# A change to a kernel

A Trainium2 kernel in raw Bass. Each change is traced through the code before it is run; then its result is given, and at the end why.

## The inputs

The reference program's inputs, by name, type and shape:

~~~text
x: float32 [4, 512, 256]
ctx_1024: float32 [4, 512, 256]
L0_ffn_rms_w: float32 [256]
L0_ffn_gate_w: float32 [8, 256]
L0_ffn_W1: float32 [8, 256, 1024]
L0_ffn_b1: float32 [8, 1024]
L0_ffn_W2: float32 [8, 1024, 256]
L0_ffn_b2: float32 [8, 256]
L1_xattn_Wq: float32 [256, 256]
L1_xattn_bq: float32 [256]
L1_xattn_Wk: float32 [256, 256]
L1_xattn_bk: float32 [256]
L1_xattn_Wv: float32 [256, 256]
L1_xattn_bv: float32 [256]
L1_xattn_Wo: float32 [256, 256]
L1_xattn_bo: float32 [256]
L1_ffn_gate_w: float32 [256, 8]
L1_ffn_w1: float32 [8, 256, 1024]
L1_ffn_w2: float32 [8, 1024, 256]
~~~

## The kernel

This version passes the check below. Parts that the changes do not touch are left out, as marked.

~~~python
from contextlib import ExitStack
import concourse.bass as bass
from concourse import mybir
ALU = mybir.AluOpType
ACT = mybir.ActivationFunctionType
AX = mybir.AxisListType
F32 = mybir.dt.float32
F32R = mybir.dt.float32r
BF16 = mybir.dt.bfloat16
I32 = mybir.dt.int32
U32 = mybir.dt.uint32
P = 128
B, T, D = 4, 512, 256
H, HD = 16, 16
E, F = 8, 1024
NT = B * T // P
TB = T // P
DC = D // P
FC = F // P
HG = 4
NG = H // HG
SLOTS = B * NG
STEPS = SLOTS * TB
VW = 32
PAIR = 2
HALF_P = P // 2
QK_ROWS = 3 * HD
BIAS_ROWS = 4
MAX_ROWS = 2 * PAIR
AHEAD = 8
SEL_TILES = B * T // P + E - 1
CAP = 2 * T // E
LN_EPS = 1e-5
RMS_EPS = 1e-6
RSQRT_MAGIC = float(0x5F3759DF)
W0_COLS = DC * F + FC * D + FC + D
class Counter:
    def __init__(self, eng, sem):
        self.eng, self.sem, self.n = eng, sem, 0
    def link(self, ins):
        self.n += 1
        ins.then_inc(self.sem, 1)
        self.eng.wait_ge(self.sem, self.n)
def wait_from(eng, sem, value):
    if not isinstance(value, int) or value > 0:
        eng.wait_ge(sem, value)
def turns(eng, n, body):
    body(0)
    with eng.Fori(1, n) as it:
        body(it)
def rsqrt(dve, chain, y, x, tmp, scale, eps):
    v, u = tmp
    chain.link(dve.tensor_scalar(v, x, scale, eps, ALU.mult, ALU.add))
    chain.link(dve.tensor_scalar(u.bitcast(I32), v.bitcast(I32), 1, None, ALU.logical_shift_right))
    chain.link(dve.tensor_scalar(y.bitcast(I32), u.bitcast(I32), -1.0, RSQRT_MAGIC, ALU.mult, ALU.add))
    for _ in range(3):
        chain.link(dve.tensor_tensor(u, y, y, ALU.mult))
        chain.link(dve.scalar_tensor_tensor(u, u, -0.5, v, ALU.mult, ALU.mult))
        chain.link(dve.scalar_tensor_tensor(y, u, 1.5, y, ALU.add, ALU.mult))
# ... lines 60 to 66 left out
    def put(job, t, pos=1):
        for n in range(n_pieces.get(job[0], 1)):
            pieces.setdefault((t, pos), []).append((job, n))
            if n + 1 < n_pieces.get(job[0], 1):
                t, pos = (t, 1) if pos == 0 else (t + 1, 0)
        ended.setdefault((t, pos), []).append(job)
# ... lines 73 to 75 left out
        first = [("q", 0), ("q", 1)]
# ... lines 77 to 80 left out
        first = [("qt", 0), ("qt", 1), ("q", 0), ("q", 1)]
# ... lines 82 to 97 left out
    index = {}
    for job in first + [job for t in steps for pos in range(2) for job, n in pieces.get((t, pos), []) if n == 0]:
        index[job] = len(index)
# ... lines 101 to 103 left out
def ring_schedule():
    place, owner = {}, []
    for t in range(-AHEAD, STEPS):
        for half in range(2):
            for kind, n in (("s", 2 * t + half), ("m", 2 * (t + AHEAD) + half)):
                if 0 <= n < 2 * STEPS:
                    place[kind, n] = len(owner)
                    owner.append((kind, n))
    return place, owner
def attention(nc, m, layer, dram):
    first, pieces, ended, steps, index, q_at = attention_schedule(layer)
# ... lines 115 to 117 left out
    M_ROWS = QK_ROWS + n_bias
    S_ROWS = M_ROWS + MAX_ROWS
    NV = 2 if layer == 0 else B
    with ExitStack() as ctx:
        def sb(name, shape, dt):
            return ctx.enter_context(nc.sbuf_tensor(f"a{layer}_{name}", shape, dt))
        def sem(name):
            return m.ctx.enter_context(nc.semaphore(f"a{layer}_{name}"))
        ka = sb("ka", [P, 2, NG, PAIR, T], F32R)
        qa = sb("qa", [P, 2, NG, PAIR, T], F32R)
# ... lines 128 to 159 left out
            att_t = sb("att_t", [P, DC, T], F32)
        x_in = [sem(f"x_in{b}") for b in range(B)]
        if layer == 0:
            consts_in = sem("consts_in")
            ctx_in = [sem(f"ctx_in{i}") for i in range(2)]
            k_ready = sem("k_ready")
            k_first = sem("k_first")
            k_stored = sem("k_stored")
        else:
            k_loaded = [[sem(f"k_loaded{i}{part}") for part in range(2)] for i in range(2)]
            v_full = sem("v_full")
            bo_full = sem("bo_full")
            bo_ready = sem("bo_ready")
        rows_in = sem("rows_in")
        vaug_set = sem("vaug_set")
        q_ready = sem("q_ready")
        q_first = sem("q_first")
        q_stored = [sem(f"q_stored{i}") for i in range(2)]
        loaded = [sem(f"loaded{i}") for i in range(2)]
        stats_done = sem("stats_done")
        xn_ready = sem("xn_ready")
        misc_full = sem("misc_full")
        misc_free = sem("misc_free")
        mx_full = sem("mx_full")
        mx_read = sem("mx_read")
        neg_ready = sem("neg_ready")
        max_in = [sem(f"max_in{i}") for i in range(2)]
        st_full = sem("st_full")
        exp_done = sem("exp_done")
        v_ready = sem("v_ready")
        pv_done = sem("pv_done")
        out_copied = sem("out_copied")
        att_added = sem("att_added")
        dve_chain = sem("dve_chain")
        pool_chain = sem("pool_chain")
        x = m.x
        misc = m.ps_misc
        ring = m.ps_ring
        n_const = 2
        n_ctx = 2
        n_rows = 6 if layer == 0 else 2
        k_scr = dram["k_scr"]
        q_scr = dram["q_scr"]
        channels = "(c p) t -> p c t"
        def unit(kind, n):
            r = 2 * (place[kind, n] % 3)
            return ring[:, r:r + 2]
        def bank(job):
            return ring[:, index[job]] if layer == 1 and job in first else misc
        def groups(b, part):
            cut = 1 if b == 0 else 2
            return (0, cut) if part == 0 else (cut, NG)
        def store_keys(eng, b):
            for r, part in enumerate((0, 0, 1)):
                eng.dma_start(k_scr[b, r].rearrange(channels, p=P), kst[:, part].bitcast(F32)).then_inc(k_stored if b else k_first, 16)
        def store_queries(eng, i):
            b, j = i // 2, i % 2
            for r, part in enumerate((0, 1, 0)):
                eng.dma_start(q_scr[b, r, :, 2 * j * P:2 * (j + 1) * P].rearrange(channels, p=P), qst[:, j, part].bitcast(F32)).then_inc(q_stored[j] if b else q_first, 16)
        def keys_free(eng, b):
            if b == 1:
                eng.wait_ge(k_first, 48)
            elif b >= 2:
                eng.wait_ge(k_stored, 48 * (b - 1))
        def split_keys(eng, chain, b):
            keys_free(eng, b)
            chain.link(eng.tensor_copy(kst[:, 0], kf[:]))
            eng.tensor_tensor(kst[:, 1], kf[:], kst[:, 0].bitcast(F32), ALU.subtract).then_inc(k_ready, 1)
        def rotated_keys(eng, chain, b):
            eng.wait_ge(ctx_in[b % 2], 16 * n_ctx * (b // 2 + 1))
            if b:
                eng.wait_ge(k_ready, b)
            eng.tensor_tensor(kf[:], ctx_t[:, b % 2], cos_t[:].unsqueeze(1).to_broadcast([P, DC, T]), ALU.mult)
            eng.tensor_tensor(kf2[:, 0], ctx_t[:, b % 2, 1], sin_t[:], ALU.mult)
            chain.link(eng.tensor_tensor(kf2[:, 1], ctx_t[:, b % 2, 0], sin_t[:], ALU.mult))
            eng.tensor_tensor(kf[:, 0], kf[:, 0], kf2[:, 0], ALU.subtract)
            chain.link(eng.tensor_tensor(kf[:, 1], kf[:, 1], kf2[:, 1], ALU.add))
            split_keys(eng, chain, b)
        def split_queries(eng, chain, i):
            eng.wait_ge(misc_free, index["q", i] + 1)
            j = i % 2
            q = qx[:, j]
            if layer == 0:
                cos, sin = (z[:, 2 * P * j:2 * P * (j + 1)] for z in (cos_t, sin_t))
                eng.tensor_tensor(turn_a[:, j], q, cos.unsqueeze(1).to_broadcast([P, DC, 2 * P]), ALU.mult)
                eng.tensor_tensor(turn_b[:, j, 0], q[:, 1], sin, ALU.mult)
                chain.link(eng.tensor_tensor(turn_b[:, j, 1], q[:, 0], sin, ALU.mult))
                eng.tensor_tensor(q[:, 0], turn_a[:, j, 0], turn_b[:, j, 0], ALU.subtract)
                chain.link(eng.tensor_tensor(q[:, 1], turn_a[:, j, 1], turn_b[:, j, 1], ALU.add))
            if 2 <= i < 4:
                eng.wait_ge(q_first, 96)
            elif i >= 4:
                eng.wait_ge(q_stored[j], 48 * (i // 2 - 1))
            chain.link(eng.tensor_copy(qst[:, j, 0], q))
            eng.tensor_tensor(qst[:, j, 1], q, qst[:, j, 0].bitcast(F32), ALU.subtract).then_inc(q_ready, 1)
        with nc.Block() as block:
            @block.sync
            def _(sp):
                def load_ctx(b):
                    if b >= 2:
                        sp.wait_ge(k_ready, b - 1)
                        sp.wait_ge(v_ready, b - 1)
                    sp.dma_start(ctx_t[:, b % 2], dram["ctx_t"][b].rearrange("p (c t) -> p c t", c=DC)).then_inc(ctx_in[b % 2], 16)
                    sp.dma_start(ctx_v[:, b % 2], dram["ctx"][b].rearrange("p (j d) -> p j d", j=TB)).then_inc(ctx_in[b % 2], 16)
                def load_x(b):
                    sp.dma_start(x[:, TB * b:TB * (b + 1)], dram["x"][b].rearrange("p (j d) -> p j d", j=TB)).then_inc(x_in[b], 16)
                def load_y(b):
                    y = probs[:].rearrange("p a h t -> p (a h t)")[:, TB * D * b:TB * D * (b + 1)].rearrange("p (j d) -> p j d", j=TB)
                    sp.dma_start(y, dram["ys"][T * b:T * (b + 1)].rearrange("(j p) d -> p j d", p=P)).then_inc(x_in[b], 16)
                def rows_in_place(dst, scr, b, part, par):
                    g0, g1 = groups(b, part)
                    rows = slice(par * HALF_P, par * HALF_P + QK_ROWS)
                    cols = slice((par * HG * PAIR + PAIR * g0) * T, (par * HG * PAIR + PAIR * g1) * T)
                    return sp.dma_start(dst[rows, b % 2, g0:g1].rearrange("r g p t -> r (g p t)").bitcast(F32),
                                        scr[b].rearrange("r (d h) t -> (r d) (h t)", d=HD)[:, cols])
                def load_keys(b, part):
                    for par in range(2):
                        rows_in_place(ka, k_scr, b, part, par).then_inc(k_loaded[b % 2][part], 16)
                def load(b, part):
                    if part == 0:
                        if b == 0:
                            if layer == 0:
                                sp.wait_ge(k_first, 48)
                            sp.wait_ge(q_first, 96)
                        else:
                            if layer == 0:
                                sp.wait_ge(k_stored, 48 * b)
                            for j in range(2):
                                sp.wait_ge(q_stored[j], 48 * b)
                        if b >= 2:
                            sp.wait_ge(st_full, 8 * NG * (b - 1))
                    elif b >= 2:
                        sp.wait_ge(mx_full, 8 * (NG * (b - 1) + groups(b, part)[0]) + 1)
                    if layer == 1 and b >= 2:
                        load_keys(b, part)
                    for par in range(2):
                        rows_in_place(qa, q_scr, b, part, par).then_inc(loaded[part], 16)
                        if layer == 0:
                            rows_in_place(ka, k_scr, b, part, par).then_inc(loaded[part], 16)
                def load_max(s):
                    b, g = s // NG, s % NG
                    sp.wait_ge(misc_free, index["m", s] + 1)
                    if b >= 2:
                        sp.wait_ge(st_full, 8 * (s - 2 * NG + 1))
                    for par in range(2):
                        rows = slice(par * HALF_P + M_ROWS, par * HALF_P + S_ROWS)
                        sp.dma_start(qa[rows, b % 2, g].bitcast(F32),
                                     max_t[MAX_ROWS * par:MAX_ROWS * (par + 1), s % 2].bitcast(F32).unsqueeze(1).to_broadcast([MAX_ROWS, PAIR, T])).then_inc(max_in[s % 2], 16)
                if layer == 0:
                    load_x(0)
                    sp.dma_start(m.ident[:], dram["ident"]).then_inc(m.ident_in, 16)
                    sp.dma_start(ctx_t[:, 0], dram["ctx_t"][0].rearrange("p (c t) -> p c t", c=DC)).then_inc(ctx_in[0], 16)
                    sp.dma_start(cos_t[:], dram["cos_t"]).then_inc(consts_in, 16)
                    sp.dma_start(sin_t[:], dram["sin_t"]).then_inc(consts_in, 16)
                    sp.dma_start(ctx_v[:, 0], dram["ctx"][0].rearrange("p (j d) -> p j d", j=TB)).then_inc(ctx_in[0], 16)
                    for b in range(1, B):
                        load_x(b)
                    load_ctx(1)
                else:
                    load_y(0)
                    load_y(1)
                    load_keys(0, 0)
                    load_y(2)
                    load_y(3)
                    load_keys(0, 1)
                if layer == 0:
                    sp.wait_ge(k_ready, 1)
                    store_keys(sp, 0)
                sp.wait_ge(q_ready, 2)
                for i in range(2):
                    store_queries(sp, i)
                for part in range(2):
                    load(0, part)
                if layer == 1:
                    for part in range(2):
                        load_keys(1, part)
                for t in steps:
                    for b in range(1, B):
                        if layer == 0 and b >= 2 and t == 16 * b - 38:
                            load_ctx(b)
                    for job in ended.get((t, 1), []):
                        if job[0] == "m":
                            load_max(job[1])
                    for b in range(1, B):
                        for part in range(2):
                            if t == 16 * b - 15 + 4 * part:
                                load(b, part)
            @block.gpsimd
            def _(pool):
                chain = Counter(pool, pool_chain)
                pool.memset(vaug[:, :, :, :, HD:HD + 1], 1.0)
                pool.memset(vaug[:, :, :, :, HD + 1:VW], 0.0).then_inc(vaug_set, 1)
                if layer == 0:
                    pool.wait_ge(x_in[0], 16)
                for par in range(2):
                    def constant_rows(dst, first, name):
                        rows = slice(par * HALF_P + first, par * HALF_P + first + 4)
                        src = (dram[name] if name == "k_select" else dram[name][par]).rearrange("r g p t -> r (g p t)")
                        pool.dma_start(dst[rows].rearrange("r f g p t -> r f (g p t)"),
                                       src.unsqueeze(1).to_broadcast([4, 2, NG * PAIR * T])).then_inc(rows_in, 16)
                    if layer == 0:
                        constant_rows(ka, QK_ROWS, "k_bias")
                        constant_rows(qa, QK_ROWS, "q_bias")
                    constant_rows(ka, M_ROWS, "k_select")
                def queries(i):
                    split_queries(pool, chain, i)
                    if i >= 2:
                        pool.wait_ge(q_ready, i + 1)
                        store_queries(pool, i)
                def keys(b):
                    rotated_keys(pool, chain, b)
                    if b:
                        pool.wait_ge(k_ready, b + 1)
                        store_keys(pool, b)
                def values(b):
                    if b >= 2:
                        pool.wait_ge(pv_done, 16 * (b - 1))
                    pool.wait_ge(vaug_set, 1)
                    pool.wait_ge(ctx_in[b % 2], 16 * n_ctx * (b // 2 + 1))
                    pool.tensor_copy(vaug[:, b % 2, :, :, 0:HD], ctx_v[:, b % 2].rearrange("p j (h d) -> p j h d", d=HD)).then_inc(v_ready, 1)
                if layer == 0:
                    pool.wait_ge(consts_in, 16 * n_const)
                    queries(0)
                    values(0)
                for t in steps:
                    if layer == 0:
                        for b in range(1, B):
                            if t == max(16 * b - 33, -AHEAD):
                                keys(b)
                            if t == 16 * b - 13:
                                values(b)
                    for pos in range(2):
                        for job in ended.get((t, pos), []):
                            if job[0] == "q":
                                queries(job[1])
                            if job[0] == "o" and layer == 0:
                                s = job[1]
                                b, g = s // NG, s % NG
                                pool.wait_ge(misc_free, index[job] + 1)
                                xs = x[:, TB * b:TB * (b + 1), g * HG * HD:(g + 1) * HG * HD]
                                pool.tensor_tensor(xs, xs, att[:, s % 2], ALU.add).then_inc(att_added, 1)
                    if layer == 1:
                        for b in range(B):
                            if t == max(16 * b - 12, -2):
                                pool.wait_ge(xn_ready, 4 * (b + 1))
                                pool.wait_ge(bo_ready, 1)
                                xs = x[:, TB * b:TB * (b + 1)]
                                pool.tensor_tensor(xs, xs, bo[:].unsqueeze(1).to_broadcast([P, TB, D]), ALU.add).then_inc(att_added, 1)
            @block.tensor
            def _(pe):
                def job_m(job, n):
                    s = job[1]
                    pe.wait_ge(neg_ready, s + 1)
                    for qt in range(TB):
                        ins = pe.transpose(misc[0:2 * MAX_ROWS, qt * P:(qt + 1) * P],
                                           neg_max[:, s % 2, qt].rearrange("p a c h -> p (a c h)").bitcast(F32), m.ident[:])
                    return ins
                def job_o(job, n):
                    s = job[1]
                    pe.wait_ge(out_copied, s + 1)
                    for qt in range(TB):
                        ins = pe.transpose(misc[:, qt * P:(qt + 1) * P], out_sb[:, s % 2, qt * P:(qt + 1) * P], m.ident[:])
                    return ins
                def job_xt(job, n):
                    i = job[1]
                    to = bank(job)
                    pe.wait_ge(xn_ready, 2 * (i + 1))
                    for c in range(DC):
                        for j in range(2):
                            ins = pe.transpose(to[:, (2 * c + j) * P:(2 * c + j + 1) * P], xn[:, i % 2, j, c * P:(c + 1) * P], m.ident[:])
                    return ins
                def job_q1(job, o):
                    i = job[1]
                    if o == 0:
                        pe.wait_ge(misc_free, index["qt", i] + 1)
                    for c in range(DC):
                        ins = pe.matmul(bank(job)[:, 2 * o * P:2 * (o + 1) * P], wq[:, c, o * P:(o + 1) * P], xnt[:, i % 2, c], start=(c == 0), stop=(c == DC - 1))
                    return ins
                def values(n):
                    b, half = n // 2, n % 2
                    if n >= 2:
                        pe.wait_ge(v_ready, n - 1)
                    for jj in range(2):
                        j = 2 * half + jj
                        for c in range(DC):
                            ins = pe.matmul(ring[:, 4 + n % 2, jj * D:(jj + 1) * D], ctx_t[:, b, c, j * P:(j + 1) * P], wv[:, c], start=(c == 0), stop=(c == DC - 1))
                    ins.then_inc(v_full, 1)
                def bias_out():
                    for c in range(DC):
                        ins = pe.matmul(m.ps_out[:, 0:D], m.bv_t[:, c:c + 1].to_broadcast([P, P]), wo[:, c], start=(c == 0), stop=(c == DC - 1))
                    ins.then_inc(bo_full, 1)
                def keep_awake(n):
                    for _ in range(n):
                        pe.matmul(misc[:, 0:P], m.ident[:], m.ident[:], start=True, stop=True)
                def job_at(job, n):
                    _, b, c = job
                    pe.wait_ge(misc_free, index["o", NG * b + NG - 1] + 1)
                    for qt in range(TB):
                        ins = pe.transpose(misc[:, qt * P:(qt + 1) * P], att[:, qt, c * P:(c + 1) * P], m.ident[:])
                    return ins
                def job_a(job, jj):
                    _, b, half = job
                    qt = 2 * half + jj
                    pe.wait_ge(misc_free, index["at", b, 1] + 1)
                    for c in range(DC):
                        ins = pe.matmul(misc[:, jj * D:(jj + 1) * D], att_t[:, c, qt * P:(qt + 1) * P], wo[:, c], start=(c == 0), stop=(c == DC - 1))
                    return ins
                run = {"m": job_m, "o": job_o, "at": job_at, "a": job_a,
                       "q": job_xt if layer == 0 else job_q1, "qt": job_xt}
                last_piece = {"a": 1, "q": layer}
                def piece(job, n):
                    if n == 0 and index[job] and not (layer == 1 and job in first):
                        pe.wait_ge(misc_free, index[job])
                    ins = run[job[0]](job, n)
                    if n == last_piece.get(job[0], 0):
                        ins.then_inc(misc_full, 1)
                def take_unit(kind, n):
                    at = place[kind, n]
                    if at >= 3:
                        was, k = owner[at - 3]
                        pe.wait_ge(mx_read if was == "m" else exp_done, k + 1)
                    return unit(kind, n)
                def maxima_scores(n):
                    if not 0 <= n < 2 * STEPS:
                        return
                    s, w = n // 8, n % 8
                    p, qt = w // TB, w % TB
                    b, g = s // NG, s % NG
                    for part in range(2):
                        if w == 0 and g == groups(b, part)[0]:
                            if layer == 0:
                                pe.wait_ge(loaded[part], 64 * (b + 1))
                            else:
                                pe.wait_ge(loaded[part], 32 * (b + 1))
                                pe.wait_ge(k_loaded[b % 2][part], 32 * (b // 2 + 1))
                    to = take_unit("m", n)
                    for par in range(2):
                        rows = slice(par * HALF_P, par * HALF_P + M_ROWS)
                        ins = pe.matmul(to[:, par], qa[rows, b % 2, g, p, qt * P:(qt + 1) * P], ka[rows, b % 2, g, p], start=True, stop=True)
                    ins.then_inc(mx_full, 1)
                def scores(n):
                    if not 0 <= n < 2 * STEPS:
                        return
                    t, p = n // 2, n % 2
                    s, kc = t // TB, t % TB
                    b, g = s // NG, s % NG
                    if kc == 0 and p == 0:
                        pe.wait_ge(max_in[s % 2], 32 * (s // 2 + 1))
                    to = take_unit("s", n)
                    for par in range(2):
                        rows = slice(par * HALF_P, par * HALF_P + S_ROWS)
                        ins = pe.matmul(to[:, par], ka[rows, b % 2, g, p, kc * P:(kc + 1) * P], qa[rows, b % 2, g, p], start=True, stop=True)
                    ins.then_inc(st_full, 1)
# ... lines 513 to 538 left out
                        piece(job, n)
                if layer == 1:
                    for n in range(4, 2 * B):
                        values(n)
                    bias_out()
                    keep_awake(24)
                    pe.wait_ge(misc_free, len(first))
                    pe.wait_ge(v_ready, 2 * B)
                    pe.wait_ge(bo_ready, 1)
                pe.wait_ge(rows_in, 16 * n_rows)
                for t in steps:
                    for half in range(2):
                        scores(2 * t + half)
                        maxima_scores(2 * (t + AHEAD) + half)
                        weigh(t - 1, half)
                        for job, n in pieces.get((t, half), []):
                            piece(job, n)
            @block.scalar
            def _(act):
                def act_job(job):
                    if job[0] in ("o", "a"):
                        return
                    act.wait_ge(misc_full, index[job] + 1)
                    if job[0] == "m":
                        s = job[1]
                        if s >= 2:
                            act.wait_ge(max_in[s % 2], 32 * (s // 2))
                        nc.scalar.copy(max_t[:, s % 2], misc[0:2 * MAX_ROWS]).then_inc(misc_free, 1)
                    elif job[0] == "qt":
                        nc.scalar.copy(xnt[:, job[1] % 2], bank(job)[:].rearrange("p (c t) -> p c t", c=DC)).then_inc(misc_free, 1)
                    elif job[0] == "q":
# ... lines 570 to 573 left out
                        if layer == 0:
                            nc.scalar.copy(qx[:, i % 2], src).then_inc(misc_free, 1)
                        else:
                            to = qst[:, i, 0] if i < 2 else qx[:, i % 2]
# ... lines 578 to 580 left out
                    elif job[0] == "at":
                        _, b, c = job
                        if b:
                            act.wait_ge(misc_full, index["a", b - 1, 1] + 1)
                        nc.scalar.copy(att_t[:, c], misc[:]).then_inc(misc_free, 1)
                def normed(i, j):
                    act.wait_ge(stats_done, (1 if i < 2 else 2) if layer == 0 else min(i // 2 + 1, 3))
                    if i >= 2:
                        act.wait_ge(misc_full, index[norm_kind, i - 2] + 1)
                    k = 2 * i + j
                    to, of = xn[:, i % 2, j], x[:, k]
                    if layer == 0:
                        to = to.rearrange("p (d e h) -> p h e d", e=2, d=HD)
                        of = of.rearrange("p (h e d) -> p h e d", e=2, d=HD)
                    nc.scalar.activation(to, of, ACT.Identity, bias=neg_mean[:, k:k + 1], scale=rstd[:, k:k + 1]).then_inc(xn_ready, 1)
                def values(n):
                    b, half = n // 2, n % 2
                    act.wait_ge(v_full, n + 1)
                    nc.scalar.copy(vaug[:, b, 2 * half:2 * half + 2, :, 0:HD], ring[:, 4 + n % 2].rearrange("p (j h d) -> p j h d", j=2, d=HD)).then_inc(v_ready, 1)
# ... lines 600 to 614 left out
                for t in steps:
# ... lines 616 to 619 left out
                    for half in range(2):
# ... lines 621 to 626 left out
                        if half == 1 and t >= TB and t % TB == 0 and t // TB <= SLOTS:
                            s = t // TB - 1
                            if s >= 2:
                                act.wait_ge(misc_full, index["o", s - 2] + 1)
                            act.wait_ge(pv_done, TB * (s + 1))
                            nc.scalar.copy(out_sb[:, s % 2], m.ps_out[:]).then_inc(out_copied, 1)
                        for job in ended.get((t, half), []):
                            act_job(job)
            @block.vector
            def _(dve):
                chain = Counter(dve, dve_chain)
                def added(b):
                    dve.wait_ge(x_in[b], 16)
                    y = probs[:].rearrange("p a h t -> p (a h t)")
                    for i in range(TB * b, TB * (b + 1)):
                        ins = dve.scalar_tensor_tensor(x[:, i], y[:, D * i:D * (i + 1)], m.score[:, i:i + 1], x[:, i], ALU.mult, ALU.add)
                    chain.link(ins)
                def tile_stats(b0, b1):
                    tiles = range(TB * b0, TB * b1)
                    cols = slice(TB * b0, TB * b1)
                    for i in tiles:
                        if layer == 0:
                            dve.wait_ge(x_in[i // TB], 16)
                        ins = dve.bn_stats(stats[:, i], x[:, i])
                    chain.link(ins)
# ... lines 652 to 654 left out
                    rsqrt(dve, chain, rstd[:, cols], mv[:, cols, 1], [z[:, cols] for z in tmp], 1.0, LN_EPS)
                    dve.scalar_tensor_tensor(neg_mean[:, cols], mv[:, cols, 0], -1.0, rstd[:, cols], ALU.mult, ALU.mult).then_inc(stats_done, 1)
                def dve_job(job):
                    if job[0] not in ("o", "a"):
                        return
                    dve.wait_ge(misc_full, index[job] + 1)
                    if job[0] == "o":
                        s = job[1]
# ... lines 663 to 669 left out
                        else:
                            dst = att[:, :, g * HG * HD:(g + 1) * HG * HD].rearrange("p j (h d) -> p j h d", d=HD)
                        dve.tensor_tensor(dst, o[:, :, :, 0:HD], rden[:].unsqueeze(3).to_broadcast([P, TB, HG, HD]), ALU.mult).then_inc(misc_free, 1)
                    else:
                        _, b, half = job
                        if half == 0:
                            dve.wait_ge(att_added, b + 1)
                        xs = x[:, TB * b + 2 * half:TB * b + 2 * half + 2]
                        dve.tensor_tensor(xs, misc[:].rearrange("p (j d) -> p j d", j=2), xs, ALU.add).then_inc(misc_free, 1)
                def maxima(n):
                    if not 0 <= n < 2 * STEPS:
                        return
                    s, w = n // 8, n % 8
                    p, qt = w // TB, w % TB
                    dve.wait_ge(mx_full, n + 1)
                    dve.tensor_reduce(row_max[:, s % 3, qt, :, p], unit("m", n), AX.X, ALU.max).then_inc(mx_read, 1)
                    if w == 7:
                        dve.wait_ge(mx_read, n + 1)
                        if s >= 2:
                            dve.wait_ge(misc_full, index["m", s - 2] + 1)
                        src = row_max[:, s % 3]
                        chain.link(dve.tensor_scalar(neg_max[:, s % 2, :, :, 0], src, -1.0, None, ALU.mult))
# ... lines 692 to 700 left out
                else:
                    added(1)
                    tile_stats(1, 2)
                    for i in range(2):
                        dve.wait_ge(misc_free, index["q", i] + 1)
                        for o in range(DC):
                            ins = dve.scalar_tensor_tensor(qst[:, i, 1, o], bank(("q", i))[:, 2 * o * P:2 * (o + 1) * P], bqk[:, 0, o:o + 1], qst[:, i, 0, o].bitcast(F32), ALU.add, ALU.subtract)
# ... lines 708 to 710 left out
                    dve.wait_ge(bo_full, 1)
                    dve.tensor_tensor(bo[:], m.ps_out[:, 0:D], m.bo[:], ALU.add).then_inc(bo_ready, 1)
                tile_stats(1 if layer == 0 else 2, B)
                for t in steps:
# ... lines 715 to 720 left out
def moe_top1(nc, m, dram):
    def kept(name, shape, dt):
        return m.between.enter_context(nc.sbuf_tensor(f"a1_{name}", shape, dt))
# ... lines 724 to 728 left out
    with ExitStack() as ctx:
        def sb(name, shape, dt):
            return ctx.enter_context(nc.sbuf_tensor(f"e0_{name}", shape, dt))
        def sem(name):
            return m.ctx.enter_context(nc.semaphore(f"e0_{name}"))
# ... lines 734 to 741 left out
        before = sb("before", [P, E, E], F32)
# ... lines 743 to 791 left out
        stats_done = sem("stats_done")
# ... lines 793 to 823 left out
        N_KEYS = B * DC
        def key_bank(u):
            return m.ps_max[:, u] if u < 2 else m.ps_st[:, (u - 2) % 3]
        def store_keys(eng, b):
            eng.wait_ge(k_low, DC * (b + 1))
            for r, part in enumerate((0, 0, 1)):
                eng.dma_start(dram["k_scr"][b, r].rearrange("(c p) t -> p c t", p=P), kst[:, b, part].bitcast(F32)).then_inc(m.k_stored, 16)
        consts = ((rms_t, "rms_t"), (gate, "gate0"), (upper, "upper"), (tie, "tie"), (steps, "steps"), (before, "before"), (tile_no, "tile_no"), (lane_no, "lane_no"), (place, "place"))
        w1_cols = DC * F
        n_tiles = SEL_TILES
        with nc.Block() as block:
            @block.sync
            def _(sp):
                for dst, src in consts:
                    sp.dma_start(dst[:], dram[src]).then_inc(consts_in, 16)
                for b in range(B):
                    sp.wait_ge(xl_ready, TB * (b + 1))
# ... lines 841 to 844 left out
                def turn_of_loop(i, ks=range(2)):
                    for k in ks:
                        n = i * 2 + k
                        e = sp.value_load(expert[0:1, bass.ds(n, 1)], min_val=0, max_val=E - 1)
                        wait_from(sp, h_full, 2 * n - 2)
                        sp.dma_start(wts[:, k, 0:w1_cols], dram["w0"][bass.ds(e, 1), :, 0:w1_cols].rearrange("a p f -> (a p) f")).then_inc(w1_in[k], 16)
                        wait_from(sp, y_copied, n - 1)
                        sp.dma_start(wts[:, k, w1_cols:], dram["w0"][bass.ds(e, 1), :, w1_cols:].rearrange("a p f -> (a p) f")).then_inc(w2_in[k], 16)
# ... lines 853 to 859 left out
                def gather(n):
                    if n >= n_tiles:
                        return
                    if n >= 2:
                        pool.wait_ge(xst_full, n - 1)
                    pool.indirect_dma_start(xs[:, n % 2], None, dram["xl"], bass.IndirectOffsetOnAxis(from_row[:, n:n + 1], 0)).then_inc(xs_in[n % 2], 16)
# ... lines 866 to 874 left out
            def _(act):
                def load_ctx(b):
                    act.dma_start(m.ctx_t[:, b], dram["ctx_t"][b].rearrange("p (c t) -> p c t", c=DC)).then_inc(ctx_in[b], 16)
                def high(u):
                    act.wait_ge(k_full, u + 1)
                    nc.scalar.activation(kst[:, u // DC, 0, u % DC], key_bank(u), ACT.Identity, bias=m.bqk[:, 1, u % DC:u % DC + 1]).then_inc(k_high, 1)
                def low(u):
                    act.wait_ge(k_rest, u + 1)
                    nc.scalar.activation(kst[:, u // DC, 1, u % DC], key_bank(u), ACT.Identity, bias=m.bqk[:, 1, u % DC:u % DC + 1]).then_inc(k_low, 1)
# ... lines 884 to 889 left out
                for dst, src in ((m.wv, "wv"), (m.wq, "wq"), (m.bv_t, "bv_t"), (m.wo, "wo"), (m.bo, "bo")):
                    act.dma_start(dst[:], dram[src]).then_inc(m.a1_consts_in, 16)
                for i in range(NT):
                    if i == 0:
# ... lines 894 to 916 left out
                def turn_of_loop(it, ks=range(2)):
                    for k in ks:
                        n = it * 2 + k
                        act.wait_ge(w2_in[k], 16 * it + 16)
                        wait_from(act, y_full, n - 1)
                        for half in range(2):
                            act.wait_ge(h_full, 2 * n + half + 1)
                            for q in range(4):
                                fc = 4 * half + q
                                nc.scalar.activation(hid[:, k, fc], m.ps_st[:, 2 * k + half, q * P:(q + 1) * P], ACT.Silu,
                                                     bias=wts[:, k, w1_cols + FC * D + fc:w1_cols + FC * D + fc + 1]).then_inc(hid_ready, 1)
# ... lines 928 to 931 left out
                def keep_awake(n):
                    for _ in range(n):
                        pe.matmul(m.ps_st[:, 3, 0:P], m.ident[:], m.ident[:], start=True, stop=True)
                def keys(u):
                    b, o = u // DC, u % DC
                    if o == 0:
                        pe.wait_ge(ctx_in[b], 16)
                    if u >= 5:
                        pe.wait_ge(k_low, u - 2)
                    for c in range(DC):
                        ins = pe.matmul(key_bank(u), wk[:, c, o * P:(o + 1) * P], m.ctx_t[:, b, c], start=(c == 0), stop=False, skip_group_check=True)
                    ins.then_inc(k_full, 1)
                def keys_rest(u):
                    pe.wait_ge(k_high, u + 1)
                    pe.matmul(key_bank(u), minus[:], kst[:, u // DC, 0, u % DC], start=False, stop=True, skip_group_check=True).then_inc(k_rest, 1)
# ... lines 947 to 994 left out
                def turn(k):
                    for c in range(DC):
                        ins = pe.transpose(m.ps_misc[:, c * P:(c + 1) * P], xs[:, k, c * P:(c + 1) * P], m.ident[:])
                    return ins
# ... lines 999 to 1103 left out
                def turn_of_loop(it, ks=range(2)):
                    for k in ks:
                        n = it * 2 + k
                        if not isinstance(n, int) or n + 1 < n_tiles:
                            dve.wait_ge(xst_full, n + 2)
                            dve.tensor_tensor(xst[:, 1 - k], turned, weight.to_broadcast([P, DC, P]), ALU.mult).then_inc(xst_ready, 1)
                        dve.wait_ge(y_full, n + 1)
                        wait_from(dve, y_stored[k], 16 * it)
                        dve.tensor_tensor(ys[:, k], m.ps_max[:, k, 0:D], wts[:, k, W0_COLS - D:W0_COLS], ALU.add).then_inc(y_copied, 1)
                turns(dve, n_tiles // 2, turn_of_loop)
                turn_of_loop(n_tiles // 2, range(1))
def moe_top_k(nc, m, dram):
    with ExitStack() as ctx:
        def sb(name, shape, dt):
            return ctx.enter_context(nc.sbuf_tensor(f"e1_{name}", shape, dt))
        def sem(name):
            return m.ctx.enter_context(nc.semaphore(f"e1_{name}"))
        x = m.x
        NE = B * E
        PICKS = 2 * NE
        PAIRS = NT // 2
        HALF = DC * F
        QUARTER = HALF // 2
# ... lines 1127 to 1140 left out
        rows = sb("rows", [PICKS, 2, T // 2], F32)
# ... lines 1142 to 1145 left out
        first = sb("first", [P, NE], F32)
# ... lines 1147 to 1189 left out
        def weight_low_ready(eng, part, e):
            if e == 0:
                eng.wait_ge(w_lo_first, part + 1)
            else:
                eng.wait_ge(w_lo[part], e)
# ... lines 1195 to 1197 left out
                def load_weights(e, part):
                    cols = slice(part * HALF, (part + 1) * HALF)
                    sp.dma_start(wf[:, cols], dram["w1"][e, :, cols]).then_inc(w_in[part], 16)
# ... lines 1201 to 1230 left out
                def gather(e):
                    for b in range(B):
                        pool.indirect_dma_start(xg[:, e % 2, b], None, dram["xl"], bass.IndirectOffsetOnAxis(token[:, e, b:b + 1], 0)).then_inc(gathered[e % 2], 16)
                def scatter(e):
                    if e:
                        pool.wait_ge(y_added[1 - e % 2], 16 * B * ((e + 1) // 2))
                    for b in range(B):
                        pool.wait_ge(y_copied, B * e + b + 1)
                        done = y_added[e % 2] if e < E - 1 else last_added[b]
                        pool.indirect_dma_start(dram["acc"], bass.IndirectOffsetOnAxis(token[:, e, b:b + 1], 0), ys[:, e % 2, b], None,
                                                compute_op=ALU.add).then_inc(done, 16)
# ... lines 1242 to 1255 left out
                def weights_high(e):
                    for part in range(2):
                        act.wait_ge(w_in[part], 16 * (e + 1))
                        cols = slice(part * HALF, (part + 1) * HALF)
                        nc.scalar.copy(wr[:, e % 2, 0, cols], wf[:, cols]).then_inc(w_hi[part], 1)
# ... lines 1261 to 1279 left out
                def keep_awake(n):
                    for _ in range(n):
                        pe.matmul(m.ps_st[:, 3, 0:P], m.ident[:], m.ident[:], start=True, stop=True)
# ... lines 1283 to 1314 left out
                def turn(e):
                    pe.wait_ge(gathered[e % 2], 16 * B * (e // 2 + 1))
                    if e:
                        pe.wait_ge(x_split, e)
                    for c in range(DC):
                        for b in range(B):
                            ins = pe.transpose(m.ps_max[:, c, b * P:(b + 1) * P], xg[:, e % 2, b, c * P:(c + 1) * P], m.ident[:])
                    ins.then_inc(x_full, 1)
# ... lines 1323 to 1395 left out
                def split_x(e):
                    dve.wait_ge(x_full, e + 1)
                    chain.link(dve.tensor_copy(xt[:, 0], m.ps_max[:]))
                    dve.tensor_tensor(xt[:, 1], m.ps_max[:], xt[:, 0].bitcast(F32), ALU.subtract).then_inc(x_split, 1)
                def weights_low(e, part, q):
                    if q == 0:
                        dve.wait_ge(w_hi[part], e + 1)
                    cols = slice(part * HALF + q * QUARTER, part * HALF + (q + 1) * QUARTER)
                    ins = dve.tensor_tensor(wr[:, e % 2, 1, cols], wf[:, cols], wr[:, e % 2, 0, cols].bitcast(F32), ALU.subtract)
                    if q == 1:
                        ins.then_inc(w_lo[part], 1)
                def weighted(e, b):
                    if b == 0 and e >= 2:
                        dve.wait_ge(y_added[e % 2], 16 * B * (e // 2))
                    dve.wait_ge(y_full, B * e + b + 1)
                    dve.tensor_scalar(ys[:, e % 2, b], y_bank[b % 2][:, 0:D], gate_w[:, b, e:e + 1], None, ALU.mult).then_inc(y_copied, 1)
# ... lines 1412 to 1435 left out
def setup(nc, ctx, dram):
# ... lines 1437 to 1439 left out
    m.x = ctx.enter_context(nc.sbuf_tensor("x_res", [P, NT, D], F32))
    m.ident = ctx.enter_context(nc.sbuf_tensor("ident", [P, P], F32))
    m.score = ctx.enter_context(nc.sbuf_tensor("score", [P, NT], F32))
    m.ps_ring = ctx.enter_context(nc.psum_tensor("ps_ring", [P, 6, 512], F32))
    m.ps_max = m.ps_ring[:, 0:2]
    m.ps_st = m.ps_ring[:, 2:6]
    m.ps_out = ctx.enter_context(nc.psum_tensor("ps_out", [P, 512], F32))
    m.ps_misc = ctx.enter_context(nc.psum_tensor("ps_misc", [P, 512], F32))
    m.ident_in = ctx.enter_context(nc.semaphore("ident_in"))
    for name, shape in (("q_scr", (B, 3, D, T)), ("k_scr", (B, 3, D, T)),
                        ("ys", (B * T + SEL_TILES * P, D)), ("xl", (B * T, D)), ("acc", (B * T, D))):
        dram[name] = nc.dram_tensor(f"scratch_{name}", shape, F32).ap()
    return m, (lambda: attention(nc, m, 0, dram), lambda: moe_top1(nc, m, dram),
               lambda: attention(nc, m, 1, dram), lambda: moe_top_k(nc, m, dram))
def program(nc, dram):
    with ExitStack() as ctx:
        _, stages = setup(nc, ctx, dram)
        for stage in stages:
            stage()
# ... lines 1459 to 1463 left out
    def parts(a):
        bits = a.view(np.uint32)
        hi = ((bits + np.uint32(0x800)) & np.uint32(0xFFFFF000)).view(f)
        return hi, (a - hi).astype(f)
# ... lines 1468 to 1471 left out
    k_bias = np.ascontiguousarray(np.stack([*parts(bias), one, one], axis=1))
    q_bias = np.ascontiguousarray(np.stack([one, one, *parts(-bias)], axis=1))
    k_select = np.zeros((2, PAIR, NG, PAIR, T), f)
# ... lines 1475 to 1499 left out
    def experts(w1, w2):
        return (w1.reshape(E, DC, P, F).transpose(0, 2, 1, 3).reshape(E, P, DC * F),
                w2.reshape(E, FC, P, D).transpose(0, 2, 1, 3).reshape(E, P, FC * D))
# ... lines 1503 to 1517 left out
def kernel(**inputs):
# ... lines 1519 to 1523 left out
    arrays, dram = {}, {}
    for name, a in {**laid_out(np, inputs), **shape_constants(np)}.items():
        arrays[f"in_{name}"] = a
        dram[name] = nc.dram_tensor(f"in_{name}", a.shape, _mybir.dt.from_np(a.dtype), kind="ExternalInput").ap()
    dram["out"] = nc.dram_tensor("out_x", (B, T, D), F32, kind="ExternalOutput").ap()
# ... lines 1529 to 1531 left out
~~~

## The check

Each version is built for the chip and then run in the instruction-level simulator with its race detector on. The run must end, and the outputs must be finite and agree with the reference within bounds. A version can fail by a data race, a semaphore race, a deadlock, NaN or inf, wrong values, a read of memory that it has not written, or a refusal by the build. The simulator fills memory that was never written with NaN and refuses most reads of bytes that still belong to an earlier tile.

## Change 1, to the kernel above

~~~diff
--- before.py
+++ after.py
@@ -166,16 +166,16 @@
             k_first = sem("k_first")
             k_stored = sem("k_stored")
         else:
-            k_loaded = [[sem(f"k_loaded{i}{part}") for part in range(2)] for i in range(2)]
             v_full = sem("v_full")
             bo_full = sem("bo_full")
             bo_ready = sem("bo_ready")
-        rows_in = sem("rows_in")
+        rows_in = [sem(f"rows_in{i}") for i in range(2)]
         vaug_set = sem("vaug_set")
         q_ready = sem("q_ready")
         q_first = sem("q_first")
         q_stored = [sem(f"q_stored{i}") for i in range(2)]
         loaded = [sem(f"loaded{i}") for i in range(2)]
+        first_loaded = sem("first_loaded")
         stats_done = sem("stats_done")
         xn_ready = sem("xn_ready")
         misc_full = sem("misc_full")
@@ -197,7 +197,8 @@
         ring = m.ps_ring
         n_const = 2
         n_ctx = 2
-        n_rows = 6 if layer == 0 else 2
+        row_pieces = (0, 1, NG)
+        n_kinds = 3 if layer == 0 else 1
         k_scr = dram["k_scr"]
         q_scr = dram["q_scr"]
         channels = "(c p) t -> p c t"
@@ -207,8 +208,9 @@
         def bank(job):
             return ring[:, index[job]] if layer == 1 and job in first else misc
         def groups(b, part):
-            cut = 1 if b == 0 else 2
-            return (0, cut) if part == 0 else (cut, NG)
+            if b == 0:
+                return ((0, 1), (1, 2), (2, NG))[part]
+            return ((0, 2), (2, NG))[part]
         def store_keys(eng, b):
             for r, part in enumerate((0, 0, 1)):
                 eng.dma_start(k_scr[b, r].rearrange(channels, p=P), kst[:, part].bitcast(F32)).then_inc(k_stored if b else k_first, 16)
@@ -272,9 +274,13 @@
                     cols = slice((par * HG * PAIR + PAIR * g0) * T, (par * HG * PAIR + PAIR * g1) * T)
                     return sp.dma_start(dst[rows, b % 2, g0:g1].rearrange("r g p t -> r (g p t)").bitcast(F32),
                                         scr[b].rearrange("r (d h) t -> (r d) (h t)", d=HD)[:, cols])
+                def landed(b, part):
+                    if b:
+                        return loaded[part]
+                    return (first_loaded, *loaded)[part]
                 def load_keys(b, part):
                     for par in range(2):
-                        rows_in_place(ka, k_scr, b, part, par).then_inc(k_loaded[b % 2][part], 16)
+                        rows_in_place(ka, k_scr, b, part, par).then_inc(landed(b, part), 16)
                 def load(b, part):
                     if part == 0:
                         if b == 0:
@@ -293,9 +299,9 @@
                     if layer == 1 and b >= 2:
                         load_keys(b, part)
                     for par in range(2):
-                        rows_in_place(qa, q_scr, b, part, par).then_inc(loaded[part], 16)
+                        rows_in_place(qa, q_scr, b, part, par).then_inc(landed(b, part), 16)
                         if layer == 0:
-                            rows_in_place(ka, k_scr, b, part, par).then_inc(loaded[part], 16)
+                            rows_in_place(ka, k_scr, b, part, par).then_inc(landed(b, part), 16)
                 def load_max(s):
                     b, g = s // NG, s % NG
                     sp.wait_ge(misc_free, index["m", s] + 1)
@@ -319,16 +325,17 @@
                     load_y(0)
                     load_y(1)
                     load_keys(0, 0)
+                    load_keys(0, 1)
                     load_y(2)
                     load_y(3)
-                    load_keys(0, 1)
+                    load_keys(0, 2)
                 if layer == 0:
                     sp.wait_ge(k_ready, 1)
                     store_keys(sp, 0)
                 sp.wait_ge(q_ready, 2)
                 for i in range(2):
                     store_queries(sp, i)
-                for part in range(2):
+                for part in range(3):
                     load(0, part)
                 if layer == 1:
                     for part in range(2):
@@ -349,18 +356,15 @@
                 chain = Counter(pool, pool_chain)
                 pool.memset(vaug[:, :, :, :, HD:HD + 1], 1.0)
                 pool.memset(vaug[:, :, :, :, HD + 1:VW], 0.0).then_inc(vaug_set, 1)
-                if layer == 0:
-                    pool.wait_ge(x_in[0], 16)
-                for par in range(2):
-                    def constant_rows(dst, first, name):
-                        rows = slice(par * HALF_P + first, par * HALF_P + first + 4)
-                        src = (dram[name] if name == "k_select" else dram[name][par]).rearrange("r g p t -> r (g p t)")
-                        pool.dma_start(dst[rows].rearrange("r f g p t -> r f (g p t)"),
-                                       src.unsqueeze(1).to_broadcast([4, 2, NG * PAIR * T])).then_inc(rows_in, 16)
-                    if layer == 0:
-                        constant_rows(ka, QK_ROWS, "k_bias")
-                        constant_rows(qa, QK_ROWS, "q_bias")
-                    constant_rows(ka, M_ROWS, "k_select")
+                def constant_rows(piece):
+                    f, g0, g1 = ((0, 0, 1), (0, 1, NG), (1, 0, NG))[piece]
+                    kinds = ((ka, QK_ROWS, "k_bias"), (qa, QK_ROWS, "q_bias"))[:2 if layer == 0 else 0] + ((ka, M_ROWS, "k_select"),)
+                    for dst, at, name in kinds:
+                        for par in range(2):
+                            src = dram[name] if name == "k_select" else dram[name][par]
+                            pool.dma_start(dst[par * HALF_P + at:par * HALF_P + at + 4, f, g0:g1].rearrange("r g p t -> r (g p t)"),
+                                           src[:, g0:g1].rearrange("r g p t -> r (g p t)")).then_inc(rows_in[piece % 2], 16)
+                constant_rows(0)
                 def queries(i):
                     split_queries(pool, chain, i)
                     if i >= 2:
@@ -380,8 +384,14 @@
                 if layer == 0:
                     pool.wait_ge(consts_in, 16 * n_const)
                     queries(0)
+                    constant_rows(1)
                     values(0)
+                    pool.wait_ge(stats_done, 2)
+                else:
+                    constant_rows(1)
                 for t in steps:
+                    if t == -4:
+                        constant_rows(2)
                     if layer == 0:
                         for b in range(1, B):
                             if t == max(16 * b - 33, -AHEAD):
@@ -485,13 +495,15 @@
                     s, w = n // 8, n % 8
                     p, qt = w // TB, w % TB
                     b, g = s // NG, s % NG
-                    for part in range(2):
+                    for part in range(2 if b else 3):
                         if w == 0 and g == groups(b, part)[0]:
-                            if layer == 0:
-                                pe.wait_ge(loaded[part], 64 * (b + 1))
+                            if s == 0:
+                                pe.wait_ge(first_loaded, 64)
                             else:
-                                pe.wait_ge(loaded[part], 32 * (b + 1))
-                                pe.wait_ge(k_loaded[b % 2][part], 32 * (b // 2 + 1))
+                                pe.wait_ge(loaded[part if b else part - 1], 64 * (b + 1))
+                            if s in row_pieces:
+                                piece = row_pieces.index(s)
+                                pe.wait_ge(rows_in[piece % 2], 32 * n_kinds * (piece // 2 + 1))
                     to = take_unit("m", n)
                     for par in range(2):
                         rows = slice(par * HALF_P, par * HALF_P + M_ROWS)
@@ -545,7 +557,8 @@
                     pe.wait_ge(misc_free, len(first))
                     pe.wait_ge(v_ready, 2 * B)
                     pe.wait_ge(bo_ready, 1)
-                pe.wait_ge(rows_in, 16 * n_rows)
+                if layer == 0:
+                    keep_awake(30)
                 for t in steps:
                     for half in range(2):
                         scores(2 * t + half)
~~~

### Trace

1. The hunks, in order.
   - Semaphores: `k_loaded` goes; `rows_in` becomes two; `first_loaded` is new.
   - `n_rows` gives way to `row_pieces = (0, 1, NG)` and `n_kinds`.
   - `groups`: slot set 0 has three parts.
   - `landed` picks the semaphore; `load_keys` and `load` use it.
   - The layer 1 prologue loads keys of b=0 in three parts; `load(0, part)` runs three times.
   - Pool: `constant_rows(piece)` runs in three pieces on `rows_in[piece % 2]`; the `x_in[0]` wait goes; a `stats_done` wait is added.
   - PE `maxima_scores`: new waits on `first_loaded`, `loaded` and `rows_in`.
   - PE: the single `rows_in` wait goes, and layer 0 gains `keep_awake(30)`, which writes `misc[:, 0:P]`.

2. Coverage of the parts. For b=0: (0,1), (1,2), (2,4) cover groups 0 to 3. For b≥1: (0,2), (2,4). In `load`, the branch `elif b >= 2` calls `groups(b, part)[0]` with part 1 only, giving 2 as before. Group 3 of b=0 was in the old second part and now arrives with part 2, for which slot 2 waits. PE is in order, so slot 3 follows that wait.

3. Counts of `loaded` in layer 0. Each `load` issues four DMAs, 64 in all. `first_loaded` reaches 64 and slot 0 waits for 64. `loaded[0]` takes part 1 of b=0 (64) and part 0 of b=1 (128). Slot 1 waits for 64, slot 4 for 128, slot 12 for 256. `loaded[1]` runs the same way from part 2. The totals agree.
   Can b=1 increments help slot 1's wait in layer 0? `load(1, 0)` is issued at t=1, after SP passed `load_max(0)`. That waits for PE's job m0, whose input needs maxima of n=7, computed at t=-5. Its exact step lies in the partly left out `attention_schedule`; the slot 1 wait is at t=-4. No fault is shown here by the printed lines.

4. The same counters in layer 1. SP issues `load_keys(0, 1)` into `loaded[0]` (32), then `load(0, 1)` for the queries (32), and then, still ahead of the step loop:
   `for part in range(2): load_keys(1, part)`
   `landed(1, 0)` is `loaded[0]`, so another 32 are in flight. Slot 1 executes `pe.wait_ge(loaded[0], 64)`. Do 64 counts mean that b=0's queries landed? The candidates are 32 (keys b=0) + 32 (queries b=0) + 32 (keys b=1), 96 in all. Between `load(0, 1)` and `load_keys(1, 0)` SP waits for nothing, since the branch `elif b >= 2` is not taken. The Trainium skill's DMA page says that completion is not FIFO per issuing engine and that DMAs in flight sharing a semaphore can fill each other's count. Keys of b=0 and b=1 can therefore meet 64 while queries of slot 1 are still landing. `loaded[1]` has the same shape at slot 2. The separate `k_loaded[b % 2][part]` had kept these apart. This is a semaphore race, in the third stage of the program.

5. `constant_rows`. Piece 0 covers f=0 group 0, piece 1 f=0 groups 1 to 3, piece 2 f=1 all groups. That is the whole of the old broadcast. Each piece issues 2·`n_kinds` DMAs, so 96 in layer 0 and 32 in layer 1. Waits: slot 0, `rows_in[0]` ≥ 96; slot 1, `rows_in[1]` ≥ 96; slot 4, `rows_in[0]` ≥ 192. In layer 1: 32, 32, 64. All are reachable. Slices such as `dst[..., f, g0:g1]` have dims r, g, p, t, and the source `src[:, g0:g1]` has the same sizes. The queue remains Pool's, which may cast float32 to float32r.
   Can piece 2, issued at Pool's t=-4, help slot 0's wait? That depends on Pool's `queries` waits from t=-8 to -5, placed by the partly left out schedule. It is left open and not counted.

6. Pool's `stats_done` wait of 2. In layer 0, `tile_stats(1, B)` adds an increment after that for b=0; the DVE prologue is partly left out. `normed` waits for `stats_done` 2 when i ≥ 2, so 2 is a reachable value. DVE's `tile_stats(1, B)` needs only x loads among printed waits. No cycle shows. Dropping the `x_in[0]` wait exposes no read, since `constant_rows` reads only DRAM constants and later x additions wait for `misc_free`.

7. The name `piece` inside `maxima_scores` is local there; the function `piece` is called from the outer loop, so that call is not affected.

8. `keep_awake(30)` in layer 0. It executes 30 times:
   `pe.matmul(misc[:, 0:P], m.ident[:], m.ident[:], start=True, stop=True)`
   What is live in `misc` then? `bank(job)` returns the ring only when `layer == 1 and job in first`, so in layer 0 the first jobs ("q", 0) and ("q", 1) use `misc`. Their indices are 0 and 1. `piece(("q", 1), 0)` waits for `misc_free` ≥ 1, and `job_xt` then transposes four blocks into `misc[:, 0:512]`. `last_piece` gives "q" the value `layer` = 0, so the last transpose raises `misc_full` to 2.

9. The reader. ACT runs `act.wait_ge(misc_full, index[job] + 1)`, that is 2, and then `nc.scalar.copy(qx[:, i % 2], src)` with an increment of `misc_free` to 2. The definition of `src` is among lines 570 to 573, but the job's output bank is `misc` by `bank`, and the increment is the release of that bank.

10. Does PE wait for `misc_free` ≥ 2 before `keep_awake`? Printed code after the first jobs' `piece(job, n)` goes to `if layer == 1:`, whose wait `pe.wait_ge(misc_free, len(first))` stands inside that branch and after its own `keep_awake(24)`. There the first jobs live in the ring, so `misc` is free. Layer 0 skips the branch and meets `keep_awake(30)` at once. The wait removed just before it was on `rows_in`, and no longer stands there either. The unseen lines 513 to 538 end right before the call of `piece` itself, so they cannot put a wait after the last one.

11. Effect: PE's queue issues identity matmuls into columns 0 to 127 directly behind the q1 transposes, while ACT reads the same bank in all quadrants. Nothing orders the write after the read. The PSUM page of the Trainium skill calls two engines on one bank and quadrant at once a collision; here the bytes overlap as well, and q1's first block may be replaced by the identity. PE's wait for `misc_free` 2 comes only with the next `misc` job, inside the step loop.

12. Weighing. Two faults stand: an unordered PE write against ACT's read of `misc` in layer 0, present on every schedule, and the shared `loaded` counts in layer 1, which come two stages later. The first is met first, in the opening prologue, and should be reported as a data race on PSUM. Wrong values would be its consequence without the detector. The forecast is a failure by data race, with the semaphore race as the alternative.

Verdict before the run: it fails with a data race (chance of passing: 3 in 100).

### Result

The version failed with a data race.

~~~text
PsumBankConflict: PSUM bank conflict (core 0): Activation READ(ps_misc) and the earlier PE WRITE(ps_misc) both use PSUM bank 7, partitions 0-31, and nothing orders them: the earlier instruction is PE instruction #17 and engine Activation is only synchronized with PE instructions through #8.
Prior Instruction I-439 :  PE Matmult out=[dt.float32@ps_misc_set:[[512, 128], [1, 128]]] in=[dt.float32@ident_set:[[128, 128], [1, 128]], dt.float32@ident_set:[[128, 128], [1, 128]]] start_tensor_calc=True stop_tensor_calc=True tile_size=(128, 128) tile_position=(0, 0) 
Current Instruction I-2102 : ACT TensorCopy wait:S[a0_misc_full]>=2 out=[dt.float32@a0_qx_set+512:[[1024, 128], [1, 512]]] in=[dt.float32@ps_misc_set:[[512, 128], [1, 512]]]  update:S[a0_misc_free]++1
~~~

## Trying a fix

Steps 8 to 11 found it: I-439 is PE #17 from `keep_awake(30)`, while I-2102 is synchronized only through #8. PE needs both first jobs' `misc_free`. Step 4's shared `loaded` and step 5's `rows_in[0]` need earlier counts landed before later DMAs.

~~~diff
--- before.py
+++ after.py
@@ -340,4 +340,5 @@
                 if layer == 1:
                     for part in range(2):
+                        sp.wait_ge(loaded[part], 64)
                         load_keys(1, part)
                 for t in steps:
@@ -392,4 +393,5 @@
                 for t in steps:
                     if t == -4:
+                        pool.wait_ge(rows_in[0], 32 * n_kinds)
                         constant_rows(2)
                     if layer == 0:
@@ -559,4 +561,5 @@
                     pe.wait_ge(bo_ready, 1)
                 if layer == 0:
+                    pe.wait_ge(misc_free, len(first))
                     keep_awake(30)
                 for t in steps:
~~~

ACT's second copy brings `misc_free` to 2 without needing later PE work, so the dummy matmuls follow both reads. SP and Pool wait only for DMAs already issued: 64 counts per `loaded` semaphore, and 96 or 32 on `rows_in[0]`. No cycle shows. The remaining risk is `load(1, part)` against slot 1's and slot 2's waits, whose order rests on partly hidden job placement, and any fault behind the first. Chance of passing: 85 in 100.

The patched version passed the check.

The run confirms, in the simulator and not on a chip, that PE's `misc_free` wait cures the reported conflict; the dummy matmuls no longer overlap ACT's second copy. SP's `loaded` waits close step 4's race by holding b=1's keys of each part until the 64 counts of b=0 on that semaphore have arrived. No run tested these hunks alone. "need earlier counts landed" is too strong for both: ordering the later DMAs after PE's wait for the earlier counts also suffices. Whether left-out job placement already orders piece 2 after slot 0's wait is not shown, so Pool's added wait may be extra order.

## Why change 1 failed

Rule: two engines must not use one PSUM bank and quadrant unordered. The message and the Trainium skill's PSUM page both state it. Before the change, PE's next write to `misc` in layer 0 was a job's, and `piece` waits for `misc_free` first. The old `keep_awake(24)` was safe because layer 1 keeps its first jobs' outputs in the ring.

On a chip the failing version is harmful: the page reports `PSUM_COLLISION` and wrong reads, and the identity may also replace the block before it is copied.

The trace in hindsight. The forecast was right: steps 8 to 11 decided it, and they hold. Step 9 lacked the definition of `src`; the message shows the full read of `misc`. Step 10's inference about the end of the unseen lines is borne out. Steps 3, 5 and 6 rested partly on left-out lines.

Step 4's second fault was never reported by a run. Its count holds: 32 + 32 + 32 = 96 against a wait for 64. An increment that a wait did not count is safe when it is ordered after the wait or after the increments that it counted; b=1's keys were ordered after neither. In the patched version SP waits for the 64 of each part first, so they come after the counted ones.

The passing run shows no deadlock from step 6's wait, and no race from the orders that steps 3 and 5 left open, of which the patch settles step 5's.

To carry over. When dummy matmuls are added to a kernel, check which other engines may still use the PSUM bank and quadrants that they write, on every path that reaches them, and whether the PE is ordered after those uses before the first dummy write.
